# A change to a kernel

A Trainium2 kernel in raw Bass. Each change is traced through the code before it is run; then its result is given, and at the end why.

## The inputs

From the reference program:

~~~python
kernel_name = 'mk_gnn_resnorm_d4_gnn_r8_aa80c3'
~~~

The reference program's inputs, by name, type and shape:

~~~text
x: float32 [256, 768]
src: int32 [4352]
dst: int32 [4352]
edge_type_3: int32 [4352]
edge_type_34: int32 [4352]
L0_gnn_query_embs: float32 [8, 64, 768]
L0_gnn_W_rel1: float32 [3, 768, 768]
L0_gnn_W_root1: float32 [768, 768]
L0_gnn_b1: float32 [768]
L0_gnn_W_rel2: float32 [3, 768, 768]
L0_gnn_W_root2: float32 [768, 768]
L0_gnn_b2: float32 [768]
L0_gnn_Wg: float32 [768, 1536]
L0_gnn_bg: float32 [768]
L0_gnn_Wq: float32 [768, 1536]
L0_gnn_bq: float32 [768]
L1_gnn_W: float32 [768, 768]
L1_gnn_b: float32 [768]
L2_gnn_W1: float32 [3, 768, 768]
L2_gnn_q1: float32 [768, 4]
L2_gnn_k1: float32 [768, 4]
L2_gnn_b1: float32 [768]
L2_gnn_W2: float32 [3, 768, 768]
L2_gnn_q2: float32 [768, 1]
L2_gnn_k2: float32 [768, 1]
L2_gnn_b2: float32 [768]
L3_gnn_W_rel: float32 [34, 768, 768]
L3_gnn_W_root: float32 [768, 768]
L3_gnn_b_rgcn: float32 [768]
L3_gnn_W_gcn: float32 [768, 768]
L3_gnn_b_gcn: float32 [768]
~~~

## The kernel

This version passes the check below. Parts that the changes do not touch are left out, as marked.

~~~python
from contextlib import ExitStack
from itertools import product
import concourse.bass as bass
from concourse import mybir
P = 128
F32 = mybir.dt.float32
F32R = mybir.dt.float32r
BF16 = mybir.dt.bfloat16
I32 = mybir.dt.int32
ALU = mybir.AluOpType
ACT = mybir.ActivationFunctionType
AX = mybir.AxisListType
NODES, FEAT, EDGES = 256, 768, 4352
NT = NODES // P
KC = FEAT // P
# ... lines 16 to 24 left out
R3, R34 = 3, 34
# ... lines 26 to 31 left out
def build(nc, A):
    with ExitStack() as ctx:
        def sb(name, shape, dt=F32):
            return ctx.enter_context(nc.sbuf_tensor(name, shape, dt))
        def sem(name):
            return ctx.enter_context(nc.semaphore(name))
        PS = ctx.enter_context(nc.psum_tensor("PS", [P, 8, 512], F32))
        W = [sb(f"W{i}", [P, KC, FEAT]) for i in range(2)]
        xN, xT = sb("xN", [P, NT, FEAT]), sb("xT", [P, KC, NODES])
        at_h = (nc.sbuf_base + 63) // 64 * 64
        hN, hT = sb("hN", [P, NT, FEAT]), sb("hT", [P, KC, NODES])
# ... lines 43 to 48 left out
        def put(name, shape, dt, at):
            return nc.alloc_sbuf_tensor_at(name, shape, dt, offset=base + int(at * 1024))
        MT = [put(f"MT{i}", [P, KC, NODES], F32, 6 * i) for i in range(2)]
        CNT = put("CNT", [P, R3, NT, NODES], F32, 12)
        NRM = put("NRM", [P, R3, NT, NODES], F32, 18)
        arena = put("arena", [P, 14848], F32, 41)
        selmem = put("selmem", [P, 3072], F32, 99)
# ... lines 56 to 70 left out
        rmax, nmax = sb("rmax", [P, 8]), sb("nmax", [P, 8])
        zsum, zinv = sb("zsum", [P, 8]), sb("zinv", [P, 8])
        def view(t, at, n, dt=F32):
            v = t[:, at:at + n]
            return v if dt == F32 else v.bitcast(dt)
        QH = [put(f"QH{h}", [P, UNITS, GATE_B, THIRD], F32R, 24 + 24 * h) for h in range(2)]
        SIG = [view(arena, 7936 + 1024 * i, 1024) for i in range(2)]
        PRD = [view(arena, 9984 + 1024 * i, 1024) for i in range(2)]
        QD = [view(arena, 12032 + 1024 * i, 1024) for i in range(2)]
        qiT, tanhT = MT[0][:], MT[1][:]
        alphaT = view(arena, 7936, 1536).rearrange("p (k n) -> p k n", k=KC)
        qiN = hN
        qT = [MT[0], MT[1]]
        def tiles3(bank):
            return PS[:, bank:bank + 3, :].rearrange("p b n -> p (b n)").rearrange("p (t q f) -> p t q f", t=NT, q=3)
        def query_rows(part, t, j, h):
            return QH[h][HQ * part:HQ * part + HQ, 3 * t:3 * t + 3].rearrange("p q (c j) f -> p j c q f", j=2)[:, j]
        def query_sums(t, j, h):
            return tiles3(3 * t)[QLEN * j + HQ * h:QLEN * j + HQ * h + HQ]
# ... lines 90 to 95 stand in the diff
        EX = [view(arena, 10752 + 768 * i, 768) for i in range(2)]
        TS = [put(f"T{x}", [P, KC, NODES], F32R, 6 * i) for i, x in enumerate(("hi", "lo"))]
        WT = [[put(f"WT{x}{b}", [P, KC, THIRD], F32R, 12 + 12 * b + 6 * i) for b in range(2)] for i, x in enumerate(("hi", "lo"))]
        PT = [view(arena, 12288 + 768 * i, 768).rearrange("p (c n) -> p c n", c=R3 * NT) for i in range(2)]
        SEL = put("SEL", [P, QUADS, P], F32R, 96)
        RED = view(selmem, 7 * 256, 256).rearrange("p (i m) -> p i m", i=QUADS)
        CN = view(selmem, 0, 1536).rearrange("p (t c) -> p t c", t=NT)
        NM = view(selmem, 1536, 1536).rearrange("p (t c) -> p t c", t=NT)
        OH = view(arena, 7936, 1156).rearrange("p (r c) -> p r c", r=R34)
        RUN = view(arena, 9092, 1156)
        KEEP = view(arena, 10248, 1156)
        OHB = view(arena, 11404, 578, BF16).rearrange("p (r c) -> p r c", r=R34)
        PRES, INCL, SLOT1 = (hN[0:R34, 0, 256 * i:256 * i + 256] for i in range(3))
        SLOTB = hN[0:R34, 1, 0:128].bitcast(BF16)
        WS = [[put(f"W{x}{q}", [P, KC, THIRD], F32R, 41 + 12 * q + 6 * i) for q in range(3)] for i, x in enumerate(("hi", "lo"))]
        MS = [[put(f"M{x}{b}", [P, KC, NODES], F32R, 77 + 12 * b + 6 * i) for b in range(2)] for i, x in enumerate(("hi", "lo"))]
        XS = [put(f"X{x}", [P, NT, FEAT], F32R, 6 * i) for i, x in enumerate(("hi", "lo"))]
        BB = put("BB", [P, NT * NODES], F32R, 12)
        CT = [put(f"CT{j}", [P, NODES], F32R, 14 + j) for j in range(2)]
        YS = [[put(f"Y{x}{b}", [P, THIRD], F32R, 16 + 2 * b + i) for b in range(2)] for i, x in enumerate(("hi", "lo"))]
        OS = [put(f"OS{j}", [P, 2, NODES], BF16, 20 + j) for j in range(2)]
        OT = [put(f"OT{j}", [P, 2, P], BF16, 22 + 0.5 * j) for j in range(2)]
        SLB = put("SLB", [P, R34 * NODES], BF16, 24)
# ... lines 119 to 129 left out
        key_ready, rc_step = sem("key_ready"), sem("rc_step")
# ... lines 131 to 133 left out
        S1L = put("S1L", [P, EC, NODES], BF16, 24)
        A34 = [CNT[:, i] for i in range(2)]
        N34 = [NRM[:, i] for i in range(2)]
        keys_in, x_in, bg_in, small_in, out_done = (sem(n) for n in ("keys_in", "x_in", "bg_in", "small_in", "out_done"))
        q_in = [sem("q_in0"), sem("q_in1")]
        first_in = [sem("first_in0"), sem("first_in1")]
        w_in = [sem("w_in0"), sem("w_in1")]
        qd_in = [sem("qd_in0"), sem("qd_in1")]
        w_used = sem("w_used")
        pool_step, consts = sem("pool_step"), sem("consts")
        dve_step = sem("dve_step")
        sel_ready, s1_ready, e_ready = sem("sel_ready"), sem("s1_ready"), sem("e_ready")
        cnt_summed, cnt_copied = sem("cnt_summed"), sem("cnt_copied")
        deg_spread, nrm_ready = sem("deg_spread"), sem("nrm_ready")
        ai_ready, deg_summed, dinv_sd, dinv_ready = sem("ai_ready"), sem("deg_summed"), sem("dinv_sd"), sem("dinv_ready")
        agg_done, mt_copied = sem("agg_done"), sem("mt_copied")
        q_done, qg_hi, qg_ready = sem("q_done"), sem("qg_hi"), sem("qg_ready")
        relu_done = sem("relu_done")
        hg_hi, hg_ready, hg_copied = sem("hg_hi"), sem("hg_ready"), sem("hg_copied")
        sums_done, attn_done, prod_done, red_done = sem("sums_done"), sem("attn_done"), sem("prod_done"), sem("red_done")
        qi_copied, qi_turned, qiT_copied, tanh_done = sem("qi_copied"), sem("qi_turned"), sem("qiT_copied"), sem("tanh_done")
        alpha_done, gate_done = sem("alpha_done"), sem("gate_done")
        h_turned, hN_ready = sem("h_turned"), sem("hN_ready")
# ... lines 157 to 162 stand in the diff
        key_spread, score_done, max_ready, exp_done = sem("key_spread"), sem("score_done"), sem("max_ready"), sem("exp_done")
        p_ready, p_turned, pt_copied, att_sum, att_done = (sem(n) for n in ("p_ready", "p_turned", "pt_copied", "att_sum", "att_done"))
        elu_min, elu_exp = sem("elu_min"), sem("elu_exp")
        enc_done, h1_copied = sem("enc_done"), sem("h1_copied")
        run_ready, offs_done, d1_ready, c34_done, slots_ready, bad_ready, bad_summed, flag_ready, idx_ready = (
            sem(n) for n in ("run_ready", "offs_done", "d1_ready", "c34_done", "slots_ready", "bad_ready", "bad_summed",
                             "flag_ready", "idx_ready"))
        zero_out, tab_out, slot_in, sorted_out, sorted_in = (sem(n) for n in ("zero_out", "tab_out", "slot_in", "sorted_out", "sorted_in"))
        xs_hi, xs_ready, oh_ready, b_done, bb_ready, c_done, rc_max, rc_ready = (
            sem(n) for n in ("xs_hi", "xs_ready", "oh_ready", "b_done", "bb_ready", "c_done", "rc_max", "rc_ready"))
        msum_done, ms_hi, ms_ready, w_hi, w_lo, y_done, y_hi, y_ready, scat_done, ct_ready = (
            sem(n) for n in ("msum_done", "ms_hi", "ms_ready", "w_hi", "w_lo", "y_done", "y_hi", "y_ready", "scat_done", "ct_ready"))
        turned = lambda a: a.rearrange("(p t) n -> p t n", t=KC)
        WgT, WqT = A["WgT"], A["WqT"]
        gate_w = [WgT[0:FEAT], WqT[0:FEAT], WqT[FEAT:]]
        stream = [WgT[FEAT:], A["W_root1"]] + [A["W_rel1"][r] for r in range(R3)] + gate_w
        stream += [A["W_root2"]] + [A["W_rel2"][r] for r in range(R3)] + gate_w
        stream += [A["L1_W"]] + [A["W1"][r] for r in range(R3)] + [A["W2"][r] for r in range(R3)] + [A["L3_root"]]
        FIRST34 = len(stream)
# ... lines 182 to 184 left out
        def _(sp):
            for i, n in enumerate(("src", "dst", "t3", "t34")):
                sp.dma_start(keys[:, i, :], A[n].rearrange("(p c) -> p c", c=EC)).then_inc(keys_in, 16)
            for m, w in enumerate(stream):
                if m < 2:
                    sp.dma_start(qT[m][:], turned(A["qT"])[:, :, m * NODES:(m + 1) * NODES]).then_inc(q_in[m], 16)
                else:
                    sp.wait_ge(w_used, m - 1)
                if m == 0:
                    for q in range(3):
                        cols = slice(q * THIRD, (q + 1) * THIRD)
                        sp.dma_start(W[0][:, :, cols], turned(w)[:, :, cols]).then_inc(w_in[0] if q == 2 else first_in[q], 16)
                else:
                    sp.dma_start(W[m % 2][:], turned(w)).then_inc(w_in[m % 2], 16)
            with sp.Fori(0, LOOP34 + 1) as i:
                for j in range(2):
                    sp.wait_ge(w_used, i * 2 + (FIRST34 + j - 1))
                    sp.dma_start(W[(FIRST34 + j) % 2][:], A["L3_rel"][bass.ds(i * 2 + j, 1)].rearrange("a (p t) n -> p (a t) n", t=KC)
                                 ).then_inc(w_in[(FIRST34 + j) % 2], 16)
            m = FIRST34 + R34
            sp.wait_ge(w_used, m - 1)
            sp.dma_start(W[m % 2][:], turned(A["L3_gcn"])).then_inc(w_in[m % 2], 16)
            sp.wait_ge(ln_done, 4)
            sp.dma_start(A["out"].rearrange("(t p) f -> p t f", p=P), xN[:]).then_inc(out_done, 16)
            sp.wait_ge(out_done, 16)
        @block.gpsimd
        def _(pool):
# ... lines 212 to 238 left out
            nc.gpsimd.affine_select(out=ident[:], in_=ident[:], compare_op=ALU.not_equal, fill=1.0, base=0,
                                    pattern=[[-1, P]], channel_multiplier=1).then_inc(consts, 1)
            pool.wait_ge(w_in[0], 16)
            pool.dma_start(xN[:], A["x"].rearrange("(t p) f -> p t f", p=P)).then_inc(x_in, 16)
            pool.dma_start(xT[:], turned(A["xT"])).then_inc(x_in, 16)
            pool.wait_ge(cnt_summed, R3)
            for i, n in enumerate(("b1", "b2", "bq")):
                pool.dma_start(biasT[:, i, :], A[n].rearrange("(p t) -> p t", t=KC)).then_inc(small_in, 16)
            for i, n in enumerate(("b_gcn", "L1_b", "L2_b1", "L2_b2", "b_rgcn")):
                pool.dma_start(biasN[:, i, :], A[n].partition_broadcast(P)).then_inc(small_in, 16)
            for t, n in ((qk1, "qk1"), (qk2, "qk2")):
                pool.dma_start(t[:], turned(A[n])).then_inc(small_in, 16)
            pool.wait_ge(slots_ready, 1)
            pool.dma_start(slot_tab.rearrange("(r n) a -> r (n a)", r=R34), SLOT1).then_inc(tab_out, 16)
            pool.dma_start(slot_tabb.rearrange("(r n) -> r n", r=R34), SLOTB).then_inc(tab_out, 16)
            def queries(u, h):
                for j in range(4):
                    pool.dma_start(QD[h][HQ * j:HQ * j + HQ, :], A["qU"][bass.ds(u, 1), HQ * h:HQ * h + HQ].rearrange(
                        "a l n -> (a l) n")).then_inc(qd_in[h], 16)
            pool.wait_ge(c34_done, 1)
# ... lines 259 to 264 stand in the diff
                pool.dma_start(QH[1][64:P], QH[0][64:P]).then_inc(hg_copied, 16)
                with pool.Fori(1, UNITS) as u:
                    for h in range(2):
                        pool.wait_ge(prod_done, u * UB + (g * UNITS * UB + (h - 1) * QUADS + 1))
                        queries(u, h)
            pool.wait_ge(idx_ready, 1)
            pool.wait_ge(tab_out, 32)
            pool.wait_ge(zero_out, 16)
            for c in range(EC):
                pool.indirect_dma_start(PAY[:, c, 1:2], None, slot_tab, bass.IndirectOffsetOnAxis(GIX[:, c:c + 1], 0)
                                        ).then_inc(slot_in, 16)
            pool.wait_ge(slot_in, 16 * EC)
            for c in range(EC):
                pool.indirect_dma_start(by_rel, bass.IndirectOffsetOnAxis(POS[:, c:c + 1], 0), PAY[:, c, :], None
                                        ).then_inc(sorted_out, 16)
            pool.wait_ge(sorted_out, 16 * EC)
            pool.dma_start(KS[:].rearrange("p a b -> p (a b)"), by_rel[0:R34 * CAP].rearrange("(p a) b -> p (a b)", p=P)).then_inc(sorted_in, 16)
            pool.wait_ge(wt_used, 3 * 2 * R3)
            pool.dma_start(SLB[:], slot_tabb.partition_broadcast(P)).then_inc(sorted_in, 16)
        @block.tensor
        def _(pe):
            def weights(m):
                pe.wait_ge(w_in[m % 2], 16 * (m // 2 + 1))
            def natural(bank, T, Wm, first=True, last=True):
                for t in range(NT):
                    for h in range(2):
                        for k in range(KC):
                            mm = pe.matmul(PS[:, bank + 2 * t + h, 0:HALF], T[:, k, t * P:(t + 1) * P],
                                           Wm[:, k, h * HALF:(h + 1) * HALF],
                                           start=first and k == 0, stop=last and k == KC - 1)
                return mm
            def turned_product(bank, T, Wm, first=True, last=True):
                for m in range(KC):
                    for k in range(KC):
                        mm = pe.matmul(PS[:, bank + m // 2, (m % 2) * NODES:(m % 2 + 1) * NODES], Wm[:, k, m::KC],
                                       T[:, k, :], start=first and k == 0 and m % 2 == 0,
                                       stop=last and k == KC - 1 and m % 2 == 1, skip_group_check=True)
                return mm
# ... lines 303 to 316 left out
            def natural3(T, Wm, bank=0, first=False, last=False, tiles=range(NT), thirds=range(3)):
                for t in tiles:
                    for q in thirds:
                        at = 3 * t + q
                        out = PS[:, bank + at // 2, (at % 2) * THIRD:(at % 2 + 1) * THIRD]
                        for k in range(KC):
                            mm = pe.matmul(out, T[:, k, t * P:(t + 1) * P], Wm[:, k, q * THIRD:(q + 1) * THIRD],
                                           start=first and k == 0 and at % 2 == 0,
                                           stop=last and k == KC - 1 and at % 2 == 1, skip_group_check=True)
                return mm
            def aggregate(n, x, nrm):
                for j in range(3):
                    if not isinstance(n, int) or n * 3 + j > 1:
                        pe.wait_ge(mt_copied, n * 3 + j - 1)
# ... lines 331 to 335 left out
                    mm.then_inc(agg_done, 1)
# ... lines 337 to 348 left out
            pe.sem_inc(red_done, 1)
            pe.wait_ge(consts, 2)
            pe.wait_ge(bg_in, 16)
            for at in range(4 * 3):
                pe.matmul(PS[:, at // 2, (at % 2) * THIRD:(at % 2 + 1) * THIRD], ones[0:1, :],
                          biasN[0:1, 5, at % 3 * THIRD:(at % 3 + 1) * THIRD], start=at % 2 == 0, stop=False, skip_group_check=True)
            pe.wait_ge(q_in[0], 16)
            for q in range(3):
                pe.wait_ge(w_in[0] if q == 2 else first_in[q], 16)
                mm = natural3(qT[0], W[0], last=True, thirds=[q])
            mm.then_inc(q_done, 1)
            for r in range(R3):
                if r == 0:
                    pe.wait_ge(s1_ready, 1)
                counts(r, r % 2, bank=6)
                if r < 2:
                    if r == 0:
                        pe.wait_ge(q_in[1], 16)
                    mm = natural3(qT[1], W[0], bank=3, last=True, tiles=[r])
                    if r == 1:
# ... lines 369 to 394 stand in the diff
                                  start=True, stop=True).then_inc(offs_done, 1)
                        pe.wait_ge(d1_ready, 1)
                        for c in range(EC):
                            mm = pe.matmul(PS[0:R34, 5, NODES:2 * NODES], OHB[:, :, c], E[1][:, c, :], start=c == 0, stop=c == EC - 1)
                        mm.then_inc(c34_done, 1)
                    if n == 1:
                        pe.wait_ge(bad_ready, 1)
                        pe.matmul(PS[:, 4, 0:1], ones[0:R34, :], bad[0:R34, 0:1], start=True, stop=True).then_inc(bad_summed, 1)
                        pe.wait_ge(ai_ready, 1)
                        for t in range(NT):
                            for s in range(NT):
                                mm = pe.matmul(PS[:, 5, t:t + 1], AI[:, s, t * P:(t + 1) * P], ones[:, 0:1],
                                               start=s == 0, stop=s == NT - 1)
                        mm.then_inc(deg_summed, 1)
# ... lines 409 to 414 stand in the diff
                pe.wait_ge(sel_ready, 4)
                def sums(u, c, n):
                    h, i = divmod(c % UB, QUADS)
                    if c >= 2 or g:
                        pe.wait_ge(attn_done, n - 1)
                    if c == QUADS:
                        pe.wait_ge(hg_copied, 16 * (g + 1))
                    for b in range(GATE_B):
                        mm = pe.matmul(PS[:, 2 * (c % 2) + b // 2, (b % 2) * THIRD:(b % 2 + 1) * THIRD], SEL[:, i, :],
                                       QH[h][:, bass.ds(u + c // UB, 1), b, :].rearrange("p a f -> p (a f)"), start=True, stop=True)
                    mm.then_inc(sums_done, 1)
                def reduce(c, n):
                    s, i = divmod(c, UB)
                    pe.wait_ge(prod_done, n + 2)
                    for b in range(GATE_B):
                        mm = pe.matmul(PS[32 * b:32 * b + 32, 6 + s, 0:THIRD], RED[:, i % QUADS, :],
                                       PRD[c % 2][:, b * THIRD:(b + 1) * THIRD], start=i == 0, stop=i == UB - 1)
                    mm.then_inc(red_done, 1)
                with pe.Fori(0, UNITS // 2) as u2:
# ... lines 434 to 444 left out
                weights(m0 + 5)
                turned_product(3, hT, W[(m0 + 5) % 2], last=False).then_inc(w_used, 1)
                pe.wait_ge(qiT_copied, g + 1)
                weights(m0 + 6)
                turned_product(3, qiT, W[(m0 + 6) % 2], first=False).then_inc(w_used, 1)
                pe.wait_ge(gate_done, g + 1)
                to_natural(0, hT).then_inc(h_turned, 1)
            def turn_x(n):
                pe.wait_ge(ln_done, n)
                to_turned(0, xN).then_inc(x_turned, 1)
# ... lines 455 to 457 left out
            weights(m)
            natural(4, xT, W[m % 2]).then_inc(w_used, 1)
            def gcn_aggregate(n):
                pe.wait_ge(gcn_scaled, n)
                for t in range(NT):
                    for h in range(2):
                        for s in range(NT):
                            mm = pe.matmul(PS[:, 2 * t + h, 0:HALF], AI[:, s, t * P:(t + 1) * P],
                                           hN[:, s, h * HALF:(h + 1) * HALF], start=s == 0, stop=s == NT - 1)
# ... lines 467 to 490 left out
            def rows(n, bank):
                for q in range(3):
                    w = 3 * n + q
                    pe.wait_ge(wt_ready, w + 1)
                    for t in range(NT):
                        at = 3 * t + q
                        for i, (k, (a, b)) in enumerate(product(range(KC), ((0, 0), (1, 0), (0, 1)))):
                            mm = pe.matmul(PS[:, bank + at // 2, (at % 2) * THIRD:(at % 2 + 1) * THIRD],
                                           TS[a][:, k, t * P:(t + 1) * P], WT[b][w % 2][:, k, :],
                                           start=i == 0 and at in (0, 3, 4), stop=i == 3 * KC - 1 and q == 2, skip_group_check=True)
# ... lines 501 to 503 left out
            for l, (H, qk) in enumerate(((HEADS1, qk1), (1, qk2))):
# ... lines 505 to 560 left out
                if l == 0:
                    pe.wait_ge(att_done, 1)
                    to_turned(0, hN).then_inc(h_turned, 1)
# ... lines 564 to 566 left out
            weights(m)
            pe.wait_ge(ln_done, 3)
            natural3(xT, W[m % 2], first=True).then_inc(w_used, 1)
# ... lines 570 to 597 left out
            def third_product(p, s, mb):
# ... lines 599 to 603 left out
                else:
                    pe.wait_ge(w_used, p * 2 + (FIRST34 + j + 1))
# ... lines 606 to 613 left out
            def scatter(p, s, last=False):
# ... lines 615 to 618 left out
                for t in range(NT):
                    at = 3 * t + q
                    for part in range(2):
                        mm = pe.matmul(PS[:, at // 2, (at % 2) * THIRD:(at % 2 + 1) * THIRD], CT[j][:, t * P:(t + 1) * P],
                                       YS[part][s % 2][:], start=False, stop=last and part == 1, skip_group_check=True)
                return mm.then_inc(enc_done if last else scat_done, 1)
            def pair(p, mb, first=False, nxt=True):
                for s in range(6):
# ... lines 627 to 629 left out
                    elif not first:
# ... lines 631 to 637 left out
                if not nxt:
                    scatter(p, 5, last=True)
            overflow = pe.value_load(flag[0:1, 0:1])
            with pe.If(overflow < 1):
                for x in (c_done, y_done, scat_done):
                    pe.sem_inc(x, CREDIT)
# ... lines 644 to 648 left out
                pair(0, 0, first=True)
# ... lines 650 to 654 left out
            with pe.Else():
# ... lines 656 to 658 left out
                def relation(r, j, nxt=True, last=False):
# ... lines 660 to 662 left out
                    aggregate(r + 2 * R3, xN, N34[j])
                    if nxt:
                        spread_counts(r + (R3 + 1), A34[1 - j])
                    pe.wait_ge(mt_copied, (r + (2 * R3 + 1)) * 3)
                    slot = (FIRST34 + j) % 2
                    pe.wait_ge(w_in[slot], (r - j) * 8 + 16 * ((FIRST34 + j) // 2 + 1))
                    mm = natural3(MT[j], W[slot], last=last)
                    mm.then_inc(w_used, 1)
# ... lines 671 to 675 left out
                relation(R34 - 1, 1, nxt=False, last=True)
                pe.wait_ge(w_used, FIRST34 + R34)
                pe.sem_inc(enc_done, 1)
            pe.wait_ge(h1_copied, 1)
            to_turned(4, hN).then_inc(h_turned, 1)
            pe.wait_ge(hN_ready, 3)
            m = FIRST34 + R34
            weights(m)
            natural(4, hT, W[m % 2]).then_inc(w_used, 1)
            gcn_aggregate(2)
        @block.scalar
        def _(act):
            def turned_out(bank):
                return PS[:, bank:bank + 3, :].rearrange("p b (k n) -> p (b k) n", k=2)
            def counts_copy(n, cnt, bank=4):
                act.wait_ge(cnt_summed, n + 1)
                nc.scalar.copy(cnt, PS[:, bank, :].rearrange("p (s n) -> p s n", s=NT)).then_inc(cnt_copied, 1)
            def mt_copy(n, buf):
                for j in range(3):
                    act.wait_ge(agg_done, n * 3 + (j + 1))
                    nc.scalar.copy(MT[buf][:, 2 * j:2 * j + 2, :], PS[:, 6 + j % 2, :].rearrange("p (k n) -> p k n", k=2)
                                   ).then_inc(mt_copied, 1)
            for r in range(R3):
                if r:
                    t = r - 1
                    act.wait_ge(q_done if t == 0 else w_used, 1)
# ... lines 702 to 709 stand in the diff
                    mt_copy(n, n % 2)
                    if n == 1:
                        act.wait_ge(deg_summed, 1)
# ... lines 713 to 719 stand in the diff
                ins.then_inc(relu_done, 1)
                act.wait_ge(w_used, 7 * g + 6)
                for b in range(GATE_B):
                    nc.scalar.copy(node_rows(0, b), tiles3(3)[32 * b:32 * b + 32]).then_inc(hg_hi, 1)
                with act.Fori(0, UNITS // 2) as u2:
                    for c in range(2 * UB):
                        n = u2 * (2 * UB) + (g * UNITS * UB + c)
                        act.wait_ge(sums_done, n + 1)
                        act.wait_ge(prod_done, n if c or g else u2 * (2 * UB) + 1)
                        nc.scalar.activation(SIG[c % 2], PS[:, 2 * (c % 2):2 * (c % 2) + 2, :].rearrange("p b n -> p (b n)"),
                                             ACT.Sigmoid).then_inc(attn_done, 1)
                act.wait_ge(qiT_copied, g + 1)
                nc.scalar.activation(tanhT, turned_out(0), ACT.Tanh).then_inc(tanh_done, 1)
                act.wait_ge(w_used, 7 * g + 8)
                for m in range(KC):
                    ins = nc.scalar.activation(alphaT[:, m, :], PS[:, 3 + m // 2, (m % 2) * NODES:(m % 2 + 1) * NODES],
                                               ACT.Sigmoid, bias=biasT[:, 2, m:m + 1])
                ins.then_inc(alpha_done, 1)
            def norm_x(n):
                act.wait_ge(var_ready, n)
                nc.scalar.activation(sd[:], mv[:, :, 1], ACT.Sqrt, bias=eps[:, 0:1]).then_inc(sd_ready, 1)
            def turn_x(n):
                act.wait_ge(x_turned, n)
                nc.scalar.copy(xT[:], turned_out(0)).then_inc(xT_ready, 1)
            def scale_rows(n):
                act.wait_ge(w_used, 16 if n == 1 else FIRST34 + R34 + 1)
                if n == 1:
                    act.wait_ge(dinv_ready, 1)
                for t in range(NT):
                    ins = nc.scalar.activation(hN[:, t, :].rearrange("p (h f) -> p h f", h=2), PS[:, 4 + 2 * t:6 + 2 * t, 0:HALF],
# ... lines 750 to 753 left out
            def third_hi(w):
                n, q = divmod(w, 3)
                m = 16 + n
                if q == 0:
                    act.wait_ge(w_in[m % 2], 16 * (m // 2 + 1))
                if w >= 2:
                    act.wait_ge(wt_used, w - 1)
                nc.scalar.copy(WT[0][w % 2][:], W[m % 2][:, :, q * THIRD:(q + 1) * THIRD]).then_inc(wt_hi, 1)
# ... lines 762 to 767 left out
            nc.scalar.copy(TS[0][:], turned_out(0)).then_inc(xT_ready, 1)
            u0 = 0
            for l, H in enumerate((HEADS1, 1)):
                for r in range(R3):
# ... lines 772 to 775 left out
                    nc.scalar.copy(XR[:, r].rearrange("p t f -> p (t f)"),
# ... lines 777 to 797 left out
                if l == 0:
                    act.wait_ge(elu_min, 1)
                    nc.scalar.activation(xT[:], MT[0][:], ACT.Exp).then_inc(elu_exp, 1)
                    act.wait_ge(h_turned, 3)
                    nc.scalar.copy(TS[0][:], turned_out(0)).then_inc(hN_ready, 1)
            norm_x(3)
            turn_x(3)
            def weight_hi(p, s):
# ... lines 806 to 809 left out
                if q == 0:
                    act.wait_ge(w_in[slot], p * 16 + 16 * ((FIRST34 + j) // 2 + 1))
                act.wait_ge(y_done, p * 6 + (s - 2 + CREDIT))
                nc.scalar.copy(WS[0][q][:], W[slot][:, :, q * THIRD:(q + 1) * THIRD]).then_inc(w_hi, 1)
            def counts_hi(p):
# ... lines 815 to 817 left out
                nc.scalar.copy(BB[:], PS[:, 7, :]).then_inc(bb_ready, 1)
            def sums_hi(p, i, mb):
# ... lines 820 to 822 left out
                nc.scalar.copy(MS[0][mb][:, 2 * i:2 * i + 2, :], PS[:, 5 + i % 2, :].rearrange("p (k n) -> p k n", k=2)
# ... lines 824 to 831 left out
            def pair(p, mb, first=False, nxt=True):
                for s in range(6):
                    if s:
                        rows_hi(p, s - 1, mb)
                    elif not first:
# ... lines 837 to 849 left out
            with act.If(overflow < 1):
                nc.scalar.copy(XS[0][:], xN[:]).then_inc(xs_hi, 1)
# ... lines 852 to 856 left out
                pair(0, 0, first=True)
# ... lines 858 to 862 left out
            with act.Else():
                counts_copy(R3, A34[0])
                def relation(r, j, nxt=True):
# ... lines 866 to 868 left out
                    act.wait_ge(w_used, r + (FIRST34 - 1))
# ... lines 870 to 876 left out
            nc.scalar.copy(hT[:], turned_out(4)).then_inc(hN_ready, 1)
# ... lines 878 to 880 left out
        def _(dve):
# ... lines 882 to 887 left out
            dve.sem_inc(prod_done, 1)
            dve.sem_inc(qi_copied, 2)
# ... lines 890 to 899 left out
            for r in range(R3 + 1):
# ... lines 901 to 906 left out
                if r >= 1:
                    n = r - 1
                    if n != 1:
                        t = n // 2
                        for j, h in product(range(2), range(2)):
                            dve.wait_ge(qg_hi, 4 * t + 2 * j + h + 1)
                            V.tensor_tensor(query_rows(1, t, j, h), query_sums(t, j, h), query_rows(0, t, j, h).bitcast(F32),
                                            ALU.subtract).then_inc(qg_ready, 1)
# ... lines 915 to 946 left out
            then(V.tensor_tensor(t34f[:, 2, :], spare[:], t34f[:, 1, :], ALU.subtract))
# ... lines 948 to 951 left out
            then(V.tensor_scalar(GIX[:], t34f[:, 2, :], -1.0, None, ALU.add))
            V.tensor_copy(PAY[:, :, 0], keyf[:, 0, :]).then_inc(idx_ready, 1)
            dve.wait_ge(c34_done, 1)
            sv = SEL[:].rearrange("p i (j l) -> p (i j) l", j=4)
            for i in range(4):
                rows = slice(32 * i, 32 * i + 32)
                V.tensor_copy(sv[rows], ident[rows, rows].unsqueeze(1 if i < 2 else 2).to_broadcast([32, BN, HQ])
                              ).then_inc(sel_ready, 1)
            dve.wait_ge(c34_done, 1)
            C34 = PS[0:R34, 5, NODES:2 * NODES]
            V.tensor_reduce(bad[0:R34, 1:2], C34, AX.X, ALU.add)
            then(V.tensor_scalar(PRES, C34, 0.5, None, ALU.is_gt))
            then(V.tensor_tensor_scan(INCL, ones[0:R34, 0:1].to_broadcast([R34, NODES]), PRES, 0.0, ALU.mult, ALU.add))
            then(V.tensor_tensor(SLOT1, INCL, PRES, ALU.mult))
            V.tensor_copy(SLOTB, SLOT1).then_inc(slots_ready, 1)
            then(V.tensor_scalar(bad[0:R34, 0:1], INCL[:, NODES - 1:NODES], float(P), None, ALU.is_gt))
            V.scalar_tensor_tensor(out=bad[0:R34, 0:1], in0=bad[0:R34, 1:2], scalar=float(CAP), in1=bad[0:R34, 0:1],
                                   op0=ALU.is_gt, op1=ALU.add).then_inc(bad_ready, 1)
            dve.wait_ge(bad_summed, 1)
# ... lines 971 to 976 stand in the diff
                    V.tensor_tensor(node_rows(1, b), tiles3(3)[32 * b:32 * b + 32], node_rows(0, b).bitcast(F32),
                                    ALU.subtract).then_inc(hg_ready, 1)
                dve.wait_ge(tab_out, 32)
                qiU = qiN[:].rearrange("p t (q f) -> p (t q) f", q=3)
                with dve.Fori(0, UNITS // 2) as u2:
                    n0 = u2 * (2 * UB) + g * UNITS * UB
                    def copy_sum(s):
                        dve.wait_ge(red_done, n0 + (UB * (s + 1) + 1))
                        V.tensor_copy(qiU[:, bass.ds(u2 * 2 + s, 1), :].rearrange("p a f -> p (a f)"), PS[:, 6 + s, 0:THIRD]
                                      ).then_inc(qi_copied, 1)
                    for c in range(2 * UB):
                        s, (h, i) = c // UB, divmod(c % UB, QUADS)
                        if i == 0:
                            dve.wait_ge(qd_in[h], u2 * 128 + 64 * (g * UNITS + s + 1))
                        dve.wait_ge(attn_done, n0 + (c + 1))
                        dve.wait_ge(red_done, n0 + c if c or g else u2 * (2 * UB) + 1)
                        V.tensor_tensor(PRD[i % 2], SIG[i % 2], QD[h], ALU.mult).then_inc(prod_done, 1)
                        if c == UB + 3:
                            copy_sum(0)
                    copy_sum(1)
                dve.wait_ge(qi_turned, g + 1)
                V.tensor_copy(qiT, PS[:, 0:3, :].rearrange("p b (k n) -> p (b k) n", k=2)).then_inc(qiT_copied, 1)
                dve.wait_ge(tanh_done, g + 1)
                then(V.tensor_tensor(tanhT, tanhT, hT[:], ALU.subtract))
# ... lines 1001 to 1006 stand in the diff
                    if g == 0:
                        ins = V.tensor_copy(hN[:, t, :].rearrange("p (n k) -> p k n", k=KC), ps)
                    else:
                        xv = xN[:, t, :].rearrange("p (n k) -> p k n", k=KC)
# ... lines 1011 to 1016 stand in the diff
                for t in range(NT):
                    for h in range(2):
                        ins = V.bn_stats(stats[:, t, h, :], xN[:, t, h * HALF:(h + 1) * HALF])
                then(ins)
                for t in range(NT):
                    ins = V.bn_aggr(mv[:, t, :], stats[:, t, :, :])
                ins.then_inc(var_ready, 1)
                dve.wait_ge(sd_ready, n)
                then(V.reciprocal(rstd[:], sd[:]))
                for t in range(NT):
                    ins = V.tensor_scalar(xN[:, t, :], xN[:, t, :], mv[:, t, 0:1], rstd[:, t:t + 1], ALU.subtract, ALU.mult)
                ins.then_inc(ln_done, 1)
                dve.wait_ge(ln_done, n)
            def gcn_out(n, bias):
                then(V.tensor_tensor(xN[:], xN[:], biasN[:, bias, :].unsqueeze(1).to_broadcast([P, NT, FEAT]), ALU.add))
                dve.wait_ge(gcn_sum, n)
                for t in range(NT):
                    xv = xN[:, t, :].rearrange("p (h f) -> p h f", h=2)
                    ins = V.scalar_tensor_tensor(out=xv, in0=PS[:, 2 * t:2 * t + 2, 0:HALF], scalar=dinv[:, t:t + 1], in1=xv,
# ... lines 1036 to 1041 left out
            def third_lo(w):
                n, q = divmod(w, 3)
                dve.wait_ge(wt_hi, w + 1)
                V.tensor_tensor(WT[1][w % 2][:], W[n % 2][:, :, q * THIRD:(q + 1) * THIRD], WT[0][w % 2][:].bitcast(F32),
                                ALU.subtract).then_inc(wt_ready, 1)
                if q == 2:
                    dve.wait_ge(wt_ready, w + 1)
                    dve.sem_inc(w_used, 1)
            def rows_lo_turned(l):
                dve.wait_ge(*((xT_ready, 2) if l == 0 else (hN_ready, 2)))
                V.tensor_tensor(TS[1][:], PS[:, 0:3, :].rearrange("p b (k n) -> p (b k) n", k=2), TS[0][:].bitcast(F32),
                                ALU.subtract).then_inc(ts_ready, 1)
# ... lines 1054 to 1063 left out
            for l, (H, bias) in enumerate(((HEADS1, 2), (1, 3))):
# ... lines 1065 to 1110 left out
                if l == 1:
                    then(V.tensor_tensor(xN[:], xN[:], biasN[:, bias, :].unsqueeze(1).to_broadcast([P, NT, FEAT]), ALU.add))
                width = min(FEAT // H, HALF)
                for h in range(H):
                    for t in range(NT):
                        c = (u0 + 2 * h + t) % 8
                        for part in range(FEAT // H // width):
                            at = h * (FEAT // H) + part * width
                            other = biasN[:, bias, at:at + width] if l == 0 else xN[:, t, at:at + width]
                            dest = hN if l == 0 else xN
# ... lines 1121 to 1125 left out
                if l == 0:
                    flat = lambda a: a.rearrange("p a b -> p (a b)")
                    V.tensor_scalar(flat(MT[0][:]), flat(hN[:]), 0.0, None, ALU.min).then_inc(elu_min, 1)
                    then(V.tensor_scalar(hN[:], hN[:], 0.0, -1.0, ALU.max, ALU.add))
                    dve.wait_ge(elu_exp, 1)
                    V.tensor_tensor(flat(hN[:]), flat(hN[:]), flat(xT[:]), ALU.add).then_inc(att_done, 1)
# ... lines 1132 to 1134 left out
            def weight_lo(p, s):
# ... lines 1136 to 1139 left out
                V.tensor_tensor(WS[1][q][:], W[(FIRST34 + j) % 2][:, :, q * THIRD:(q + 1) * THIRD], WS[0][q][:].bitcast(F32),
                                ALU.subtract).then_inc(w_lo if q < 2 else w_used, 1)
# ... lines 1142 to 1159 left out
            def sums_lo(p, i, mb):
                dve.wait_ge(ms_hi, p * 3 + (i + 1))
                V.tensor_tensor(MS[1][mb][:, 2 * i:2 * i + 2, :], PS[:, 5 + i % 2, :].rearrange("p (k n) -> p k n", k=2),
                                MS[0][mb][:, 2 * i:2 * i + 2, :].bitcast(F32), ALU.subtract).then_inc(ms_ready, 1)
            def rows_lo(p, s, mb):
                dve.wait_ge(y_hi, p * 6 + (s + 1))
                V.scalar_tensor_tensor(out=YS[1][s % 2][:], in0=PS[:, 3 + s % 2, 0:THIRD], scalar=rcs[:, mb, s // 3:s // 3 + 1],
                                       in1=YS[0][s % 2][:].bitcast(F32), op0=ALU.mult, op1=ALU.subtract).then_inc(y_ready, 1)
            def pair(p, mb, first=False, nxt=True):
                for s in range(6):
# ... lines 1170 to 1173 left out
                    elif not first:
# ... lines 1175 to 1199 left out
            def normalise34(r, j):
# ... lines 1201 to 1205 left out
                dve.wait_ge(agg_done, (r + (2 * R3 - 1)) * 3)
# ... lines 1207 to 1209 left out
            with dve.If(overflow < 1):
                for x in (rc_ready, ms_ready, y_ready):
                    dve.sem_inc(x, CREDIT)
                pair_onehots(0)
                dve.wait_ge(xs_hi, 1)
                V.tensor_tensor(XS[1][:], xN[:], XS[0][:].bitcast(F32), ALU.subtract).then_inc(xs_ready, 1)
# ... lines 1216 to 1220 left out
                pair(0, 0, first=True)
# ... lines 1222 to 1237 left out
            V.tensor_tensor(hN[:], PS[:, 0:3, :].rearrange("p b n -> p (b n)").rearrange("p (t f) -> p t f", t=NT),
# ... lines 1239 to 1241 left out
_IN = {
    "x": ("x", None), "xT": ("x", "T"), "qU": ("L0_gnn_query_embs", "units"), "qT": ("L0_gnn_query_embs", "rowsT"),
    "src": ("src", None), "dst": ("dst", None), "t3": ("edge_type_3", None), "t34": ("edge_type_34", None),
# ... lines 1245 to 1277 left out
~~~

## The check

Each version is built for the chip and then run in the instruction-level simulator with its race detector on. The run must end, and the outputs must be finite and agree with the reference within bounds. A version can fail by a data race, a semaphore race, a deadlock, NaN or inf, wrong values, a read of memory that it has not written, or a refusal by the build. The simulator fills memory that was never written with NaN and refuses most reads of bytes that still belong to an earlier tile.

## Change 1, to the kernel above

~~~diff
--- before.py
+++ after.py
@@ -90,6 +90,9 @@
         def node_rows(part, b):
             return QH[0][64 + BN * part:64 + BN * part + BN, :, b, :].rearrange("p (t q) f -> p t q f", t=NT)
         E = [put(f"E{i}", [P, EC, NODES], BF16, 72 + 17 * i)[:] for i in range(2)]
+        WL = [[put(f"WL{x}{b}", [P, KC, 2, P], F32R, 72 + 12 * b + 6 * i) for b in range(2)] for i, x in enumerate(("hi", "lo"))]
+        def third_turned(Wm, q):
+            return Wm[:].rearrange("p k (f c) -> p k c f", c=KC)[:, :, 2 * q:2 * q + 2, :]
         XR = view(arena, 0, 4608).rearrange("p (r t f) -> p r t f", r=R3, t=NT)
         XT = view(arena, 4608, 4608).rearrange("p (r k n) -> p r k n", r=R3, k=KC)
         SC = [view(arena, 9216 + 768 * i, 768) for i in range(2)]
@@ -157,6 +160,8 @@
         var_ready, sd_ready, ln_done, x_turned, xT_ready = (sem(n) for n in ("var_ready", "sd_ready", "ln_done", "x_turned", "xT_ready"))
         gcn_scaled, gcn_sum = sem("gcn_scaled"), sem("gcn_sum")
         cn_turned, cn_ready = sem("cn_turned"), sem("cn_ready")
+        wl_hi, wl_ready, wl_used = sem("wl_hi"), sem("wl_ready"), sem("wl_used")
+        hs_hi, hs_ready, mt_hi = sem("hs_hi"), sem("hs_ready"), sem("mt_hi")
         wt_hi, wt_ready, wt_used, ts_ready = sem("wt_hi"), sem("wt_ready"), sem("wt_used"), sem("ts_ready")
         xr_copied, xr_turned, xrT_copied = sem("xr_copied"), sem("xr_turned"), sem("xrT_copied")
         qk_done, qk_copied, qkn_done, qkn_copied = sem("qk_done"), sem("qk_copied"), sem("qkn_done"), sem("qkn_copied")
@@ -259,6 +264,7 @@
             for g in range(2):
                 for h in range(2):
                     if g:
+                        pool.wait_ge(wl_used, 3 * (R3 + 1))
                         pool.wait_ge(prod_done, UNITS * UB + ((h - 1) * QUADS + 1))
                     queries(0, h)
                 pool.wait_ge(hg_ready, GATE_B * (g + 1))
@@ -369,26 +375,42 @@
                         mm.then_inc(w_used, 1)
                 spread_counts(r, CNT[:, r], bank=7)
             pe.wait_ge(qg_ready, 8)
+            def split_product(p):
+                for q in range(3):
+                    w = 3 * p + q
+                    pe.wait_ge(wl_ready, w + 1)
+                    for c in range(2):
+                        for i, (k, (a, b)) in enumerate(product(range(KC), ((0, 0), (1, 0), (0, 1)))):
+                            mm = pe.matmul(PS[:, q, c * NODES:(c + 1) * NODES], WL[b][w % 2][:, k, c, :], TS[a][:, k, :],
+                                           start=p == 0 and i == 0 and c == 0, stop=p == R3 and i == 3 * KC - 1 and c == 1,
+                                           skip_group_check=True)
+                    mm.then_inc(wl_used, 1)
             for g in range(2):
                 m0 = 1 + 7 * g
-                src, srcT = (xN, xT) if g == 0 else (hN, hT)
+                src = xN if g == 0 else hN
                 if g == 0:
                     pe.wait_ge(x_in, 32)
                 else:
                     pe.wait_ge(gate_done, 1)
-                weights(m0)
-                if g:
+                if g == 0:
+                    weights(m0)
+                    turned_product(0, xT, W[m0 % 2], last=False).then_inc(w_used, 1)
+                else:
                     pe.wait_ge(hN_ready, 1)
-                turned_product(0, srcT, W[m0 % 2], last=False).then_inc(w_used, 1)
+                    pe.wait_ge(hs_ready, 1)
+                    split_product(0)
                 for r in range(R3):
                     if g == 0 and r == 0:
                         pe.wait_ge(nrm_ready, R3)
                     n = g * R3 + r
                     aggregate(n, src, NRM[:, r])
                     pe.wait_ge(mt_copied, 3 * (n + 1))
-                    weights(m0 + 1 + r)
-                    mm = turned_product(0, MT[n % 2], W[(m0 + 1 + r) % 2], first=False, last=r == R3 - 1)
-                    mm.then_inc(w_used, 1)
+                    if g == 0:
+                        weights(m0 + 1 + r)
+                        mm = turned_product(0, MT[n % 2], W[(m0 + 1 + r) % 2], first=False, last=r == R3 - 1)
+                        mm.then_inc(w_used, 1)
+                    else:
+                        split_product(r + 1)
                     if n == 0:
                         pe.wait_ge(run_ready, 1)
                         pe.matmul(PS[:, 4, 0:R34], UT[:], RUN.rearrange("p (r c) -> p r c", r=R34)[:, :, EC - 1],
@@ -409,6 +431,7 @@
                 pe.wait_ge(relu_done, g + 1)
                 pe.wait_ge(flag_ready, 1)
                 pe.wait_ge(dinv_sd, 1)
+                pe.wait_ge(w_used, m0 + 4)
                 weights(m0 + 4)
                 natural3(hT, W[(m0 + 4) % 2], bank=3, first=True, last=True).then_inc(w_used, 1)
                 pe.wait_ge(hg_ready, GATE_B * (g + 1))
@@ -702,8 +725,30 @@
                     for j, h in product(range(2), range(2)):
                         nc.scalar.copy(query_rows(0, t, j, h), query_sums(t, j, h)).then_inc(qg_hi, 1)
                 counts_copy(r, CNT[:, r], bank=6)
+            def third_hi_turned(w):
+                m = 8 + w // 3
+                if w % 3 == 0:
+                    act.wait_ge(w_in[m % 2], 16 * (m // 2 + 1))
+                if w >= 2:
+                    act.wait_ge(wl_used, w - 1)
+                nc.scalar.copy(WL[0][w % 2][:], third_turned(W[m % 2], w % 3)).then_inc(wl_hi, 1)
             for g in range(2):
-                for r in range(R3):
+                if g:
+                    act.wait_ge(gate_done, 1)
+                    nc.scalar.copy(TS[0][:], hT[:]).then_inc(hs_hi, 1)
+                    third_hi_turned(0)
+                    third_hi_turned(1)
+                    for p in range(R3 + 1):
+                        for w in range(3 * p + 2, 3 * p + 5):
+                            if w < 3 * (R3 + 1):
+                                third_hi_turned(w)
+                        for j in range(3):
+                            if p < R3:
+                                act.wait_ge(agg_done, (R3 + p) * 3 + j + 1)
+                                nc.scalar.copy(TS[0][:, 2 * j:2 * j + 2, :], PS[:, 6 + j % 2, :].rearrange("p (k n) -> p k n", k=2)
+                                               ).then_inc(mt_hi, 1)
+                    act.wait_ge(wl_used, 3 * (R3 + 1))
+                for r in range(R3 if g == 0 else 0):
                     n = g * R3 + r
                     if r >= 2:
                         act.wait_ge(w_used, 1 + 7 * g + 1 + (r - 1))
@@ -713,7 +758,8 @@
                         nc.scalar.activation(dinv[:], PS[:, 5, 0:NT], ACT.Sqrt).then_inc(dinv_sd, 1)
                 if g == 0:
                     act.wait_ge(small_in, SMALL)
-                act.wait_ge(w_used, 7 * g + 5)
+                if g == 0:
+                    act.wait_ge(w_used, 5)
                 for m in range(KC):
                     ins = nc.scalar.activation(hT[:, m, :], PS[:, m // 2, (m % 2) * NODES:(m % 2 + 1) * NODES], ACT.Relu,
                                                bias=biasT[:, g, m:m + 1])
@@ -971,6 +1017,13 @@
             V.tensor_copy(flag[:], PS[:, 4, 0:1]).then_inc(flag_ready, 1)
             dve.wait_ge(dinv_sd, 1)
             V.reciprocal(dinv[:], dinv[:]).then_inc(dinv_ready, 1)
+            def third_lo_turned(w):
+                dve.wait_ge(wl_hi, w + 1)
+                V.tensor_tensor(WL[1][w % 2][:], third_turned(W[(8 + w // 3) % 2], w % 3), WL[0][w % 2][:].bitcast(F32),
+                                ALU.subtract).then_inc(wl_ready, 1)
+                if w % 3 == 2:
+                    dve.wait_ge(wl_ready, w + 1)
+                    dve.sem_inc(w_used, 1)
             for g in range(2):
                 for b in range(GATE_B):
                     dve.wait_ge(hg_hi, GATE_B * g + b + 1)
@@ -1001,6 +1054,9 @@
                 dve.wait_ge(alpha_done, g + 1)
                 then(V.tensor_tensor(tanhT, tanhT, alphaT, ALU.mult))
                 V.tensor_tensor(hT[:], hT[:], tanhT, ALU.add).then_inc(gate_done, 1)
+                if g == 0:
+                    dve.wait_ge(hs_hi, 1)
+                    V.tensor_tensor(TS[1][:], hT[:], TS[0][:].bitcast(F32), ALU.subtract).then_inc(hs_ready, 1)
                 dve.wait_ge(h_turned, g + 1)
                 for t in range(NT):
                     ps = PS[:, 2 * t:2 * t + 2, :].rearrange("p b n -> p (b n)")[:, 0:FEAT].rearrange("p (k n) -> p k n", k=KC)
@@ -1011,6 +1067,17 @@
                         ins = V.tensor_tensor(xv, ps, xv, ALU.add)
                 if g == 0:
                     ins.then_inc(hN_ready, 1)
+                    third_lo_turned(0)
+                    third_lo_turned(1)
+                    for p in range(R3 + 1):
+                        for w in range(3 * p + 2, 3 * p + 5):
+                            if w < 3 * (R3 + 1):
+                                third_lo_turned(w)
+                        for j in range(3):
+                            if p < R3:
+                                dve.wait_ge(mt_hi, 3 * p + j + 1)
+                                V.tensor_tensor(TS[1][:, 2 * j:2 * j + 2, :], PS[:, 6 + j % 2, :].rearrange("p (k n) -> p k n", k=2),
+                                                TS[0][:, 2 * j:2 * j + 2, :].bitcast(F32), ALU.subtract).then_inc(mt_copied, 1)
                 else:
                     then(ins)
             def layer_norm(n):
~~~

### Trace

1. The diff in order:
- Buffers: `WL` (F32R hi/lo, two slots, KiB 72 to 96 from `base`) and the column view `third_turned`.
- Semaphores: `wl_hi, wl_ready, wl_used, hs_hi, hs_ready, mt_hi`.
- Pool: a `wl_used >= 12` wait before the g=1 `QD` loads.
- PE: `split_product(p)` replaces `turned_product` in g=1, in banks 0 to 2; a new `w_used >= m0 + 4` wait.
- ACT: `third_hi_turned`, the hi halves of `TS`, no `mt_copy` in g=1; relu waits on `wl_used` there.
- DVE: `third_lo_turned` with `sem_inc(w_used)`, `TS[1]` from `hT`, the lo halves with `mt_copied`.

2. Layout. One `WL` tile is 6*2*128*4 = 6144 B. Hi0 is at 72-78, lo0 78-84, hi1 84-90, lo1 90-96. The arena starts at 41, so float 7936 is at 72: `SIG` 72-80, `PRD` 80-88, `QD` 88-96, `alphaT` 72-78. `E` spans 72-106 and `OH`/`RUN`/`KEEP`/`OHB` 72 to about 87.8. `SEL` starts at 96 and is not touched. No allocation grows, since `put` names fixed offsets.

3. Can the first `WL` writes hit live bytes? ACT waits for `gate_done >= 1`. That increment follows the DVE multiply reading `alphaT`. It also follows `alpha_done`, `qiT_copied` and `qi_turned`, hence the g=0 reductions reading `PRD` and the DVE products reading `SIG` and `QD`. The `E` and `OHB` matmuls come earlier on PE, whose matmuls complete in program order by the Trainium skill's TensorE page. DVE lo writes sit behind `wl_hi`. This region is free.

4. Can the g=1 query DMA land in `WL` while it is in use? `QD` 88-96 overlaps hi1 and lo1. Pool has `wait_ge(wl_used, 3 * (R3 + 1))`, i.e. 12, before each first load. The twelfth increment is on the last `split_product` matmul, after all `wl_ready` waits. The g=0 Fori loads, up to u=5, were consumed by DVE through `qd_in`. ACT's g=1 `SIG` writes follow its own `wl_used >= 12` wait. No overlap in time remains.

5. `TS` aliases `MT[0]` and `MT[1]`, i.e. `qiT` and `tanhT`. ACT writes `TS[0]` from `hT` after `gate_done`; the PE product reading `qiT` completed before `alpha_done`. DVE writes `TS[1]` after `hs_hi`, which follows `gate_done`, so the previous DVE instruction has finished reading `tanhT` and writing `hT`. That also covers the same-engine read-after-write of `hT`, which the skill's VectorE page says DRAIN does not protect. PE waits for `hs_ready`.

6. Does an aggregate's hi write disturb a product still reading `TS`? PE runs `split_product(0)`, then aggregate n=3. ACT waits `agg_done >= (3+0)*3+1 = 10` before writing slices 0:2. That matmul is issued after all of product 0, so product 0 has completed. For p=1 the value is 13, after product 1; for p=2 it is 16 to 18, after product 2. DVE follows through `mt_hi` 1 to 9. Product r+1 waits for `mt_copied >= 3*(n+1)`: 12, 15, 18. Both halves are written by then.

7. Banks 6 and 7. Aggregate j=2 of n=3 needs `mt_copied >= 10`, now incremented by DVE after ACT's copy and its own subtraction of bank 6. ACT may copy bank 7 while DVE reads bank 6, which are different banks. At j=2 ACT needs `agg_done` 12, which itself needs DVE's bank-6 read complete. The first g=1 increment makes 10 and the last 18, so later formulas from `2 * R3` still fit. The g=0 ACT increments were all complete, so no mixed meeting of a wait occurs.

8. Weight ring by hand. w=0: m=8, `w_in[0] >= 80`; loads 0, 2, 4, 6, 8 give 80. w=1 uses slot 1. w=2 needs `wl_used >= 1`, w=3 needs 2 and m=9 with `w_in[1] >= 80`, w=4 needs 3. Product 0 supplies 1, 2, 3 without any aggregate, so ACT reaches the aggregate copies. In p=1, w=5 needs 4: product 1 has w=3 ready and its operand was made at the end of p=0. w=6 and w=7 need 5 and 6. In p=3 only w=11 remains, needing 10. DVE has the same order of lo and `mt` work. No cycle appears.

9. `w_used`. It is 8 when g=1 starts: product m=7 precedes `alpha_done`. DVE increments after w=2, 5, 8, 11, giving 9 to 12. Load m=10 waits for 9, when hi(2) and lo(2) have read `W[0]`; `wait_ge(wl_ready, w + 1)` makes this completion. Load m=11 waits for 10, after w=5. PE waits for 12 before adding 13, so the two engines' increments are ordered. In g=0 the new wait is for 5, already supplied by products 0 to 4.

10. Indices. `third_turned` picks column 6f + 2q + c, and the old code used `m::KC` with bank m//2 and half m%2. With m = 2q + c this is bank q, half c. The start flag falls only at p=0, i=0, c=0 in each bank. The c=1 half finds bits clear and overwrites, as the PSUM page describes for groups on disjoint columns. The products (hi,hi), (lo,hi), (hi,lo) pair `TS[a]` with `WL[b]` correctly. Both operands are F32R, 128 stationary columns and 256 moving. Banks 0 to 2 were last read by DVE before `hN_ready`, which PE waits for.

11. Legality. The DVE source has three free dims (k, c, f), while the output is dense; `query_rows` has three free dims as well in a `tensor_tensor`. The SBUF inputs start on partition 0, and the PSUM subtraction has only one PSUM input. ACT and DVE may read PSUM. Copying to F32R writes SBUF.

12. Relu in g=1 overwrites `hT` after `wl_used >= 12`. Readers of the old `hT` are the two `TS` makers and `to_natural`, all earlier than that matmul. PE's `natural3` then waits for `relu_done >= 2`. `qiT` and `tanhT` are rewritten only later, after the sums. The aggregate's matmuls in lines 331 to 335 are left out, but their operands have not changed kind.

13. Weighing: no fault follows from the printed lines. The riskiest access is the `WL` slots over `QD`, closed by Pool's `wl_used >= 12`. Next is the in-place `TS` rewrite, closed by `agg_done` after each product. Split precision keeps the three leading terms, so values should stay close. The forecast is a pass.

Verdict before the run: it passes the check (chance of passing: 87 in 100).

### Result

The version passed the check.

## Why change 1 passed

A near version failed with a semaphore race:

~~~text
SemaphoreRace: PE (I-2244) increments semaphore 115:w_used from 12 to 13 and is not ordered after SP (I-132)'s wait for it >= 12, which can be met by DVE (I-7261) (incremented it to 12) and also by this update: on hardware the wait may pass after either.
~~~

From that version to this one:

~~~diff
--- before.py
+++ after.py
@@ -432,4 +432,5 @@
                 pe.wait_ge(flag_ready, 1)
                 pe.wait_ge(dinv_sd, 1)
+                pe.wait_ge(w_used, m0 + 4)
                 weights(m0 + 4)
                 natural3(hT, W[(m0 + 4) % 2], bank=3, first=True, last=True).then_inc(w_used, 1)
~~~

The easiest place to break is the handover of `w_used` between engines. In g=1 DVE raises it to 9, 10, 11 and 12 with `dve.sem_inc(w_used, 1)`, one for each of the four `split_product` weights. PE then raises it to 13 after `natural3`. SP's load of m=13 waits for `w_used >= m - 1`, which is 12.

Without the added wait, PE reaches `natural3` through `wl_ready`, `relu_done` and the arrival of m=12, whose load needs only `w_used >= 11`. The last `wl_ready` increment shows that the subtraction finished. It does not show that the separate `sem_inc` after it has executed. PE's increment could therefore be the one that makes 12. The near version's message names exactly this: PE's update from 12 to 13 against SP's wait for 12, with DVE's increment as the other way to meet it.

`pe.wait_ge(w_used, m0 + 4)` is 12 in g=1, so PE adds only after DVE's last increment. In g=0 it is 5, already supplied by PE's own five products. The deciding rule, that an increment which a wait does not count but which could also meet it must be ordered after that wait or after the increments which it counts, fits the message. By the printed lines, the near version's early load would probably still find `W[1]` already read, because PE had waited for the last `wl_ready`; not run.

On a chip. No chip run of this version is shown, and a pass in the simulator leaves that open.

The trace in hindsight. The forecast was right. Step 9 decided it: it counted `w_used` from 8 through 12 and closed the handover with "PE waits for 12 before adding 13, so the two engines' increments are ordered". The near version's message confirms that this wait is needed. Step 13 ranked other accesses as riskiest and left this handover out of its summary. Step 12 set aside the left-out lines 331 to 335 of `aggregate`, and steps 6 and 7 also depend on them for what precedes `agg_done`. The pass settles that doubt for the simulator only.

To carry over. When a shared counter's increments move from one engine to another for part of a kernel, check that the engine which adds next is ordered after each wait that does not count its increment, or after the increments which that wait counts, for example by waiting for the counter value itself. A wait on the data semaphore raised before a separate `sem_inc` does not order that increment.
